# A change to a kernel

A Trainium2 kernel in Tile. Each change is traced through the code before it is run; then its result is given, and at the end why.

## The inputs

The reference program's inputs, by name, type and shape:

~~~text
x: float32 [16, 128, 1024]
ctx_4096: float32 [16, 128, 1024]
g_xattn: float32 [1]
g_ffn: float32 [1]
L0_xattn_Wq: float32 [1024, 1024]
L0_xattn_Wk: float32 [1024, 256]
L0_xattn_Wv: float32 [1024, 256]
L0_xattn_Wo: float32 [1024, 1024]
L0_ffn_W_gate: float32 [2752, 1024]
L0_ffn_W_up: float32 [2752, 1024]
L0_ffn_W_down: float32 [1024, 2752]
~~~

## The kernel

This version passes the check below.

~~~python
import math
from contextlib import ExitStack
import concourse.bass as bass
import concourse.tile as tile
from concourse import bass_isa, mybir
from concourse._compat import with_exitstack
from concourse.bass import ts
from concourse.masks import make_identity
F32 = mybir.dt.float32
F32R = mybir.dt.float32r
AF = mybir.ActivationFunctionType
ALU = mybir.AluOpType
PSUM = bass.MemoryType.PSUM
DRAM = bass.MemoryType.DRAM
P = 128
NTOK = 2048
D = 1024
KT = D // P
FF = 2752
NFT = 22
HALF = FF - 21 * P
KV = 8
G = 4
HD = 32
TB = 512
NBLK = NTOK // TB
BPB = TB // P
EPS = 1e-5
SCALE = 1.0 / math.sqrt(HD)
CHUNKS = (range(0, 8), range(8, 16), range(16, 22))
@with_exitstack
def flamingo_kernel(ctx: ExitStack, tc: tile.TileContext, x, ctxt, gx, gf, wqkv, wo, wgu, wd, out):
    nc = tc.nc
    def pool(name, side=None, space=None):
        kw = {"name": name, "bufs": 1}
        if side:
            kw["side"] = side
        if space:
            kw["space"] = space
        return tc.tile_pool(**kw)
    cst = ctx.enter_context(pool("cst", "left"))
    dr = ctx.enter_context(pool("dr", None, DRAM))
    psA = ctx.enter_context(pool("psA", None, PSUM))
    ap = ctx.enter_context(pool("ap", "left"))
    ident = cst.tile([P, P], F32, name="ident")
    make_identity(nc, ident)
    mhalf = cst.tile([P, 1], F32, name="mhalf")
    nc.gpsimd.memset(mhalf, -0.5)
    ones = cst.tile([P, KV], F32, name="ones")
    nc.gpsimd.memset(ones, 1.0)
    zeros = cst.tile([P, KV], F32, name="zeros")
    nc.gpsimd.memset(zeros, 0.0)
    gate = cst.tile([P, 2], F32, name="gate")
    nc.sync.dma_start(gate[:, 0:1], gx.partition_broadcast(P))
    nc.sync.dma_start(gate[:, 1:2], gf.partition_broadcast(P))
    tg = cst.tile([P, 2], F32, name="tg")
    nc.scalar.activation(tg, gate, AF.Tanh)
    qhd, qld, khd, kld, vd, x1d, xhd, xld = ([None] * NBLK for _ in range(8))
    for t in range(NBLK):
        qhd[t] = dr.tile([D, TB], F32, name=f"qhd{t}")
        qld[t] = dr.tile([D, TB], F32, name=f"qld{t}")
        khd[t] = dr.tile([KV * HD, TB], F32, name=f"khd{t}")
        kld[t] = dr.tile([KV * HD, TB], F32, name=f"kld{t}")
        vd[t] = dr.tile([TB, KV * 66], F32, name=f"vd{t}")
        x1d[t] = dr.tile([TB, D], F32, name=f"x1d{t}")
        xhd[t] = dr.tile([P, KT, TB], F32, name=f"xhd{t}")
        xld[t] = dr.tile([P, KT, TB], F32, name=f"xld{t}")
    def f32(a):
        return a.bitcast(F32)
    def split(h, l, src):
        nc.scalar.copy(h, src)
        nc.vector.tensor_tensor(l, src, f32(h), ALU.subtract)
    def mm3(ps, lh, ll, rh, rl, first, last):
        nc.tensor.matmul(ps, lh, rh, start=first, stop=False)
        nc.tensor.matmul(ps, lh, rl, start=False, stop=False)
        nc.tensor.matmul(ps, ll, rh, start=False, stop=last)
    def layernorm(sp, xt, xn):
        st = sp.tile([P, 2, 6], F32, name="bst", tag="bst", bufs=2)
        for i in range(2):
            nc.vector.bn_stats(st[:, i, :], xt[:, ts(i, 512)])
        mv = sp.tile([P, 2], F32, name="mv", tag="mv", bufs=2)
        nc.vector.bn_aggr(mv, st)
        ve = sp.tile([P, 1], F32, name="ve", tag="ve", bufs=2)
        nc.vector.tensor_scalar(ve, mv[:, 1:2], EPS, None, ALU.add)
        rs = sp.tile([P, 1], F32, name="rs", tag="rs", bufs=2)
        nc.gpsimd.tensor_tensor(rs, ve, mhalf, ALU.pow)
        nc.vector.tensor_scalar(xn, xt, mv[:, 0:1], rs, ALU.subtract, ALU.mult)
    def weight(sp, src, bufs=2, shape=(P, D)):
        raw = sp.tile([P, D], F32, name="wraw", tag="wraw", bufs=2)
        wh = sp.tile([P, D], F32R, name="wh", tag="wh", bufs=bufs)
        wl = sp.tile([P, D], F32R, name="wl", tag="wl", bufs=bufs)
        nc.sync.dma_start(raw, src)
        split(wh, wl, raw)
        return wh, wl
    def project(pp, t):
        ah = pp.tile([P, KT, TB], F32R, name="ah", tag="ah", bufs=2)
        al = pp.tile([P, KT, TB], F32R, name="al", tag="al", bufs=2)
        for k in range(KT):
            raw = pp.tile([P, TB], F32, name="craw", tag="craw", bufs=3)
            nc.sync.dma_start(raw, ctxt[ts(k, P), ts(t, TB)])
            split(ah[:, k, :], al[:, k, :], raw)
        for f in range(2):
            wh, wl = weight(pp, wqkv[8 + f])
            ps = psA.tile([P, TB], F32, name="mm", tag="mm", bufs=5)
            for k in range(KT):
                mm3(ps, wh[:, ts(k, P)], wl[:, ts(k, P)], ah[:, k, :], al[:, k, :], k == 0, k == KT - 1)
            eh = pp.tile([P, TB], F32R, name="eh", tag="eh", bufs=2)
            el = pp.tile([P, TB], F32R, name="el", tag="el", bufs=2)
            split(eh, el, ps)
            nc.sync.dma_start(khd[t][ts(f, P), :], f32(eh))
            nc.sync.dma_start(kld[t][ts(f, P), :], f32(el))
        wv = [weight(pp, wqkv[10 + i]) for i in range(2)]
        for b in range(BPB):
            ps = psA.tile([P, TB], F32, name="mm", tag="mm", bufs=5)
            for k in range(KT):
                wh, wl = wv[k // 4]
                s = ts(k % 4, 256)
                mm3(ps[:, :256], ah[:, k, ts(b, P)], al[:, k, ts(b, P)], wh[:, s], wl[:, s], k == 0, k == KT - 1)
            vt = pp.tile([P, KV, 66], F32R, name="vt", tag="vt", bufs=2)
            pv = ps[:, :256].rearrange("p (h d) -> p h d", d=HD)
            nc.scalar.copy(vt[:, :, 0:HD], pv)
            nc.vector.tensor_copy(vt[:, :, HD : HD + 1], ones.unsqueeze(2))
            nc.vector.tensor_copy(vt[:, :, 2 * HD + 1 :], zeros.unsqueeze(2))
            nc.vector.tensor_tensor(vt[:, :, HD + 1 : 2 * HD + 1], pv, f32(vt[:, :, 0:HD]), ALU.subtract)
            nc.sync.dma_start(vd[t][ts(b, P), :], f32(vt).rearrange("p h d -> p (h d)"))
        ah = pp.tile([P, KT, TB], F32R, name="ah", tag="ah", bufs=2)
        al = pp.tile([P, KT, TB], F32R, name="al", tag="al", bufs=2)
        for b in range(BPB):
            xt = pp.tile([P, D], F32, name="xt", tag="xt", bufs=2)
            nc.sync.dma_start(xt, x[ts(t * BPB + b, P), :])
            xn = pp.tile([P, D], F32, name="xn", tag="xn")
            layernorm(pp, xt, xn)
            for q in range(2):
                pt = psA.tile([P, 4, P], F32, name="tr", tag="tr", bufs=1)
                for i in range(4):
                    nc.tensor.transpose(pt[:, i, :], xn[:, ts(4 * q + i, P)], ident)
                s = (slice(None), slice(4 * q, 4 * q + 4), ts(b, P))
                split(ah[s], al[s], pt)
        for f in range(8):
            wh, wl = weight(pp, wqkv[f])
            ps = psA.tile([P, TB], F32, name="mm", tag="mm", bufs=5)
            for k in range(KT):
                mm3(ps, wh[:, ts(k, P)], wl[:, ts(k, P)], ah[:, k, :], al[:, k, :], k == 0, k == KT - 1)
            eh = pp.tile([P, TB], F32R, name="eh", tag="eh", bufs=2)
            el = pp.tile([P, TB], F32R, name="el", tag="el", bufs=2)
            split(eh, el, ps)
            nc.sync.dma_start(qhd[t][ts(f, P), :], f32(eh))
            nc.sync.dma_start(qld[t][ts(f, P), :], f32(el))
    def attend(wp, t):
        for b2 in range(BPB // 2):
            oh = ap.tile([P, KV, 2, P], F32R, name="oh", tag="oh")
            ol = ap.tile([P, KV, 2, P], F32R, name="ol", tag="ol")
            for bi in range(2):
                b = 2 * b2 + bi
                bt = ts(b, P)
                ks = ap.tile([96, KV, P], F32R, name="ks", tag="ks")
                kv_view = [a[t].rearrange("(h d) t -> d h t", d=HD)[:, :, bt] for a in (khd, kld)]
                nc.sync.dma_start(f32(ks[0:32]), kv_view[0])
                nc.sync.dma_start(f32(ks[32:64]), kv_view[1])
                nc.sync.dma_start(f32(ks[64:96]), kv_view[0])
                vt = ap.tile([P, KV, 66], F32R, name="vta", tag="vta", bufs=2)
                nc.sync.dma_start(f32(vt).rearrange("p h d -> p (h d)"), vd[t][bt, :])
                sums = ap.tile([P, 32], F32, name="sums", tag="sums")
                oraw = ap.tile([P, KV, P], F32, name="oraw", tag="oraw")
                for c in range(KV // 2):
                    qs = ap.tile([96, 2 * G, P], F32R, name="qs", tag="qs", bufs=2)
                    qv = [a[t].rearrange("(h d) t -> d h t", d=HD)[:, ts(c, 2 * G), bt] for a in (qhd, qld)]
                    nc.sync.dma_start(f32(qs[0:32]), qv[0])
                    nc.sync.dma_start(f32(qs[32:64]), qv[0])
                    nc.sync.dma_start(f32(qs[64:96]), qv[1])
                    dt_ = ap.tile([P, 2, TB], F32, name="dt", tag="dt", bufs=2)
                    for j in range(2):
                        ps = psA.tile([P, TB], F32, name="sc", tag="sc", bufs=1)
                        nc.tensor.matmul(ps, ks[:, 2 * c + j, :], qs[:, ts(j, G), :], start=True, stop=True)
                        ss = ap.tile([P, TB], F32, name="ss", tag="ss", bufs=2)
                        nc.scalar.copy(ss, ps)
                        mx = ap.tile([P, TB], F32, name="mx", tag="mx", bufs=2)
                        nc.gpsimd.partition_all_reduce(mx, ss, P, bass_isa.ReduceOp.max)
                        nc.vector.tensor_tensor(dt_[:, j, :], ss, mx, ALU.subtract)
                    nc.scalar.activation(dt_, dt_, AF.Exp, scale=SCALE)
                    ph = ap.tile([P, 2, TB], F32R, name="ph", tag="ph")
                    pl = ap.tile([P, 2, TB], F32R, name="pl", tag="pl")
                    split(ph, pl, dt_)
                    os_ = ap.tile([33, 2, TB], F32, name="os", tag="os", bufs=2)
                    for j in range(2):
                        po = psA.tile([P, TB], F32, name="av", tag="av", bufs=1)
                        h = 2 * c + j
                        nc.tensor.matmul(po[:33], vt[:, h, 0:33], ph[:, j, :], start=True, stop=False)
                        nc.tensor.matmul(po[:33], vt[:, h, 0:33], pl[:, j, :], start=False, stop=False)
                        nc.tensor.matmul(po[:33], vt[:, h, 33:66], ph[:, j, :], start=False, stop=True)
                        nc.scalar.copy(os_[:, j, :], po[:33])
                    for g in range(G):
                        nc.sync.dma_start(oraw[ts(g, HD), ts(c, 2), :], os_[0:32, :, ts(g, P)])
                    nc.sync.dma_start(sums[ts(c, 32), :], os_[32:33, :, :])
                rc = ap.tile([P, 32], F32, name="rc", tag="rc")
                nc.vector.reciprocal(rc, sums)
                rd = dr.tile([KV, G, P], F32, name="rd", tag="rd", bufs=2)
                nc.sync.dma_start(rd.rearrange("h g (a b) -> (h g a) b", b=32), rc)
                rr = ap.tile([P, KV, P], F32, name="rr", tag="rr")
                for g in range(G):
                    nc.sync.dma_start(rr[ts(g, HD)], rd[:, g, :].partition_broadcast(HD))
                nc.vector.tensor_tensor(oraw, oraw, rr, ALU.mult)
                split(oh[:, :, bi, :], ol[:, :, bi, :], oraw)
            x1 = [ap.tile([P, D], F32, name="x1", tag="x1", bufs=2) for _ in range(2)]
            for bi in range(2):
                nc.sync.dma_start(x1[bi], x[ts(t * BPB + 2 * b2 + bi, P), :])
            for dh in range(2):
                acc = [psA.tile([P, TB], F32, name="mm", tag="mm", bufs=5) for _ in range(2)]
                for u in range(4):
                    wh, wl = weight(wp, wo[2 * u : 2 * u + 2, :, ts(dh, TB)].rearrange("u p d -> p u d"), shape=(P, 2, TB))
                    for i in range(2):
                        kv = 2 * u + i
                        for bi in range(2):
                            mm3(acc[bi], oh[:, kv, bi, :], ol[:, kv, bi, :], wh[:, ts(i, TB)], wl[:, ts(i, TB)], kv == 0, kv == KV - 1)
                for bi in range(2):
                    s = x1[bi][:, ts(dh, TB)]
                    nc.vector.scalar_tensor_tensor(s, acc[bi], tg[:, 0:1], s, ALU.mult, ALU.add)
            for bi in range(2):
                b = 2 * b2 + bi
                nc.sync.dma_start(x1d[t][ts(b, P), :], x1[bi])
                xn = ap.tile([P, D], F32, name="xn2", tag="xn2")
                layernorm(ap, x1[bi], xn)
                for q in range(2):
                    pt = psA.tile([P, 4, P], F32, name="tr", tag="tr", bufs=1)
                    for i in range(4):
                        nc.tensor.transpose(pt[:, i, :], xn[:, ts(4 * q + i, P)], ident)
                    eh = ap.tile([P, 4, P], F32R, name="e2h", tag="e2h")
                    el = ap.tile([P, 4, P], F32R, name="e2l", tag="e2l")
                    split(eh, el, pt)
                    nc.sync.dma_start(xhd[t][:, ts(q, 4), ts(b, P)], f32(eh))
                    nc.sync.dma_start(xld[t][:, ts(q, 4), ts(b, P)], f32(el))
    def feed(fp, t):
        ah = fp.tile([P, KT, TB], F32R, name="fh", tag="fh")
        al = fp.tile([P, KT, TB], F32R, name="fl", tag="fl")
        for q in range(2):
            nc.sync.dma_start(f32(ah[:, ts(q, 4), :]), xhd[t][:, ts(q, 4), :])
            nc.sync.dma_start(f32(al[:, ts(q, 4), :]), xld[t][:, ts(q, 4), :])
        yr = fp.tile([P, BPB, D], F32, name="yr", tag="yr")
        nc.sync.dma_start(yr, x1d[t].rearrange("(b p) d -> p b d", p=P))
        def proj(unit):
            wh, wl = weight(fp, wgu[unit])
            ps = psA.tile([P, TB], F32, name="mm", tag="mm", bufs=5)
            for k in range(KT):
                mm3(ps, wh[:, ts(k, P)], wl[:, ts(k, P)], ah[:, k, :], al[:, k, :], k == 0, k == KT - 1)
            return ps
        for ci, chunk in enumerate(CHUNKS):
            hs = {}
            for f in chunk:
                n = P if f < 21 else HALF
                sg = fp.tile([P, TB], F32, name="sg", tag="sg", bufs=2)
                hh = fp.tile([P, TB], F32R, name="hh", tag="hh", bufs=9)
                hl = fp.tile([P, TB], F32R, name="hl", tag="hl", bufs=9)
                pg = proj(2 * f)
                nc.scalar.activation(sg[:n], pg[:n], AF.Silu)
                if f < 21:
                    pu = proj(2 * f + 1)
                    nc.vector.tensor_tensor(sg, pu, sg, ALU.mult)
                    split(hh, hl, sg)
                else:
                    up = fp.tile([P, TB], F32, name="up", tag="up")
                    nc.scalar.copy(up[:n], pg[n:])
                    nc.vector.tensor_tensor(sg[:n], up[:n], sg[:n], ALU.mult)
                    split(hh[:n], hl[:n], sg[:n])
                    nc.vector.tensor_copy(hh[n:], f32(hl[:n]))
                hs[f] = hh, hl
            fs = list(chunk)
            for dh in range(2):
                acc = [psA.tile([P, TB], F32, name="mm", tag="mm", bufs=5) for _ in range(BPB)]
                for u in range(0, len(fs), 2):
                    raw = fp.tile([P, D], F32, name="wraw", tag="wraw", bufs=2)
                    wh = fp.tile([P, D], F32R, name="wh", tag="wh", bufs=2)
                    wl = fp.tile([P, D], F32R, name="wl", tag="wl", bufs=2)
                    if fs[u + 1] < 21:
                        nc.sync.dma_start(
                            raw.rearrange("p (u d) -> p u d", u=2),
                            wd[ts(fs[u] // 2, 2 * P), ts(dh, TB)].rearrange("(u p) d -> p u d", p=P),
                        )
                    else:
                        nc.sync.dma_start(raw[:, :TB], wd[ts(fs[u], P), ts(dh, TB)])
                        for z in range(2):
                            nc.sync.dma_start(raw[ts(z, HALF), TB:], wd[21 * P :, ts(dh, TB)])
                    split(wh, wl, raw)
                    for i in range(2):
                        f = fs[u + i]
                        hh, hl = hs[f]
                        first, last = u + i == 0, u + i == len(fs) - 1
                        s = ts(i, TB)
                        for b in range(BPB):
                            if f < 21:
                                mm3(acc[b], hh[:, ts(b, P)], hl[:, ts(b, P)], wh[:, s], wl[:, s], first, last)
                            else:
                                nc.tensor.matmul(acc[b], hh[:, ts(b, P)], wh[:, s], start=first, stop=False)
                                nc.tensor.matmul(acc[b], hh[:HALF, ts(b, P)], wl[:HALF, s], start=False, stop=last)
                for b in range(BPB):
                    s = yr[:, b, ts(dh, TB)]
                    nc.vector.scalar_tensor_tensor(s, acc[b], tg[:, 1:2], s, ALU.mult, ALU.add)
                    if ci == len(CHUNKS) - 1:
                        nc.sync.dma_start(out[ts(t * BPB + b, P), ts(dh, TB)], s)
    with pool("pp", "right") as pp:
        project(pp, 0)
        attend(pp, 0)
        for t in range(1, NBLK):
            project(pp, t)
    with pool("fp", "right") as fp:
        for t in range(NBLK):
            if t + 1 < NBLK:
                attend(fp, t + 1)
            feed(fp, t)
def kernel(**inputs):
    import numpy as np
    import concourse.bacc as bacc
    from concourse.bass_utils import run_bass_kernel_spmd as run
    c = np.ascontiguousarray
    w = {k[3:]: np.asarray(v) for k, v in inputs.items() if k.startswith("L0_")}
    def units(a):
        return c(a.reshape(KT, P, -1, P).transpose(2, 1, 0, 3).reshape(-1, P, D))
    g, u = w["ffn_W_gate"].T, w["ffn_W_up"].T
    n = 21 * P
    gu = np.empty((43, P, D), np.float32)
    gu[0:42:2] = units(c(g[:, :n]))
    gu[1:42:2] = units(c(u[:, :n]))
    gu[42:] = units(np.concatenate([g[:, n:], u[:, n:]], axis=1))
    wv = w["xattn_Wv"].reshape(2, 4, P, 256).transpose(0, 2, 1, 3).reshape(2, P, D)
    arrays = {
        "in_x": c(np.asarray(inputs["x"]).reshape(NTOK, D)),
        "in_ctxt": c(np.asarray(inputs["ctx_4096"]).reshape(NTOK, D).T),
        "in_gx": c(np.asarray(inputs["g_xattn"]).reshape(1)),
        "in_gf": c(np.asarray(inputs["g_ffn"]).reshape(1)),
        "in_wqkv": np.concatenate([units(w["xattn_Wq"]), units(w["xattn_Wk"]), wv]),
        "in_wo": c(w["xattn_Wo"].reshape(KV, P, D)),
        "in_wgu": gu,
        "in_wd": c(w["ffn_W_down"].T),
    }
    nc = bacc.Bacc("TRN2", target_bir_lowering=False, num_devices=1)
    args = [nc.dram_tensor(k, a.shape, mybir.dt.from_np(a.dtype), kind="ExternalInput").ap() for k, a in arrays.items()]
    args.append(nc.dram_tensor("out_x", (NTOK, D), F32, kind="ExternalOutput").ap())
    with tile.TileContext(nc) as tc:
        flamingo_kernel(tc, *args)
    r = run(nc, [arrays], core_ids=[0])
    return r.results[0]["out_x"].reshape(16, P, D)
~~~

## The check

Each version is built for the chip and then run in the instruction-level simulator with its race detector on. The run must end, and the outputs must be finite and agree with the reference within bounds. A version can fail by a data race, a semaphore race, a deadlock, NaN or inf, wrong values, a read of memory that it has not written, or a refusal by the build. The simulator fills memory that was never written with NaN and refuses most reads of bytes that still belong to an earlier tile. Tile gives a tile its slot at its first write; tiles of one tag take their slots in the order in which the code first writes them, while other ready work may be reordered; a deadlock over slots is found when the kernel is built.

## Change 1, to the kernel above

~~~diff
--- before.py
+++ after.py
@@ -27,7 +27,7 @@
 BPB = TB // P
 EPS = 1e-5
 SCALE = 1.0 / math.sqrt(HD)
-CHUNKS = (range(0, 8), range(8, 16), range(16, 22))
+CHUNKS = (range(0, 6), range(6, 12), range(12, 18), range(18, 22))
 @with_exitstack
 def flamingo_kernel(ctx: ExitStack, tc: tile.TileContext, x, ctxt, gx, gf, wqkv, wo, wgu, wd, out):
     nc = tc.nc
@@ -85,10 +85,10 @@
         rs = sp.tile([P, 1], F32, name="rs", tag="rs", bufs=2)
         nc.gpsimd.tensor_tensor(rs, ve, mhalf, ALU.pow)
         nc.vector.tensor_scalar(xn, xt, mv[:, 0:1], rs, ALU.subtract, ALU.mult)
-    def weight(sp, src, bufs=2, shape=(P, D)):
-        raw = sp.tile([P, D], F32, name="wraw", tag="wraw", bufs=2)
-        wh = sp.tile([P, D], F32R, name="wh", tag="wh", bufs=bufs)
-        wl = sp.tile([P, D], F32R, name="wl", tag="wl", bufs=bufs)
+    def weight(sp, src, pre="w", bufs=2):
+        raw = sp.tile([P, D], F32, name=pre + "raw", tag=pre + "raw", bufs=bufs)
+        wh = sp.tile([P, D], F32R, name=pre + "h", tag=pre + "h", bufs=bufs)
+        wl = sp.tile([P, D], F32R, name=pre + "l", tag=pre + "l", bufs=bufs)
         nc.sync.dma_start(raw, src)
         split(wh, wl, raw)
         return wh, wl
@@ -101,7 +101,7 @@
             split(ah[:, k, :], al[:, k, :], raw)
         for f in range(2):
             wh, wl = weight(pp, wqkv[8 + f])
-            ps = psA.tile([P, TB], F32, name="mm", tag="mm", bufs=5)
+            ps = psA.tile([P, TB], F32, name="mm", tag="mm", bufs=4)
             for k in range(KT):
                 mm3(ps, wh[:, ts(k, P)], wl[:, ts(k, P)], ah[:, k, :], al[:, k, :], k == 0, k == KT - 1)
             eh = pp.tile([P, TB], F32R, name="eh", tag="eh", bufs=2)
@@ -111,7 +111,7 @@
             nc.sync.dma_start(kld[t][ts(f, P), :], f32(el))
         wv = [weight(pp, wqkv[10 + i]) for i in range(2)]
         for b in range(BPB):
-            ps = psA.tile([P, TB], F32, name="mm", tag="mm", bufs=5)
+            ps = psA.tile([P, TB], F32, name="mm", tag="mm", bufs=4)
             for k in range(KT):
                 wh, wl = wv[k // 4]
                 s = ts(k % 4, 256)
@@ -131,14 +131,14 @@
             xn = pp.tile([P, D], F32, name="xn", tag="xn")
             layernorm(pp, xt, xn)
             for q in range(2):
-                pt = psA.tile([P, 4, P], F32, name="tr", tag="tr", bufs=1)
+                pt = psA.tile([P, 4, P], F32, name="ao", tag="ao", bufs=2)
                 for i in range(4):
                     nc.tensor.transpose(pt[:, i, :], xn[:, ts(4 * q + i, P)], ident)
                 s = (slice(None), slice(4 * q, 4 * q + 4), ts(b, P))
                 split(ah[s], al[s], pt)
         for f in range(8):
             wh, wl = weight(pp, wqkv[f])
-            ps = psA.tile([P, TB], F32, name="mm", tag="mm", bufs=5)
+            ps = psA.tile([P, TB], F32, name="mm", tag="mm", bufs=4)
             for k in range(KT):
                 mm3(ps, wh[:, ts(k, P)], wl[:, ts(k, P)], ah[:, k, :], al[:, k, :], k == 0, k == KT - 1)
             eh = pp.tile([P, TB], F32R, name="eh", tag="eh", bufs=2)
@@ -161,7 +161,7 @@
                 vt = ap.tile([P, KV, 66], F32R, name="vta", tag="vta", bufs=2)
                 nc.sync.dma_start(f32(vt).rearrange("p h d -> p (h d)"), vd[t][bt, :])
                 sums = ap.tile([P, 32], F32, name="sums", tag="sums")
-                oraw = ap.tile([P, KV, P], F32, name="oraw", tag="oraw")
+                oraw = ap.tile([P, KV, P], F32, name="big", tag="big", bufs=2)
                 for c in range(KV // 2):
                     qs = ap.tile([96, 2 * G, P], F32R, name="qs", tag="qs", bufs=2)
                     qv = [a[t].rearrange("(h d) t -> d h t", d=HD)[:, ts(c, 2 * G), bt] for a in (qhd, qld)]
@@ -196,7 +196,7 @@
                 nc.vector.reciprocal(rc, sums)
                 rd = dr.tile([KV, G, P], F32, name="rd", tag="rd", bufs=2)
                 nc.sync.dma_start(rd.rearrange("h g (a b) -> (h g a) b", b=32), rc)
-                rr = ap.tile([P, KV, P], F32, name="rr", tag="rr")
+                rr = ap.tile([P, KV, P], F32, name="big", tag="big", bufs=2)
                 for g in range(G):
                     nc.sync.dma_start(rr[ts(g, HD)], rd[:, g, :].partition_broadcast(HD))
                 nc.vector.tensor_tensor(oraw, oraw, rr, ALU.mult)
@@ -205,9 +205,9 @@
             for bi in range(2):
                 nc.sync.dma_start(x1[bi], x[ts(t * BPB + 2 * b2 + bi, P), :])
             for dh in range(2):
-                acc = [psA.tile([P, TB], F32, name="mm", tag="mm", bufs=5) for _ in range(2)]
+                acc = [psA.tile([P, TB], F32, name="ao", tag="ao", bufs=2) for _ in range(2)]
                 for u in range(4):
-                    wh, wl = weight(wp, wo[2 * u : 2 * u + 2, :, ts(dh, TB)].rearrange("u p d -> p u d"), shape=(P, 2, TB))
+                    wh, wl = weight(ap, wo[2 * u : 2 * u + 2, :, ts(dh, TB)].rearrange("u p d -> p u d"), "o", 1)
                     for i in range(2):
                         kv = 2 * u + i
                         for bi in range(2):
@@ -218,10 +218,10 @@
             for bi in range(2):
                 b = 2 * b2 + bi
                 nc.sync.dma_start(x1d[t][ts(b, P), :], x1[bi])
-                xn = ap.tile([P, D], F32, name="xn2", tag="xn2")
+                xn = ap.tile([P, D], F32, name="big", tag="big", bufs=2)
                 layernorm(ap, x1[bi], xn)
                 for q in range(2):
-                    pt = psA.tile([P, 4, P], F32, name="tr", tag="tr", bufs=1)
+                    pt = psA.tile([P, 4, P], F32, name="ao", tag="ao", bufs=2)
                     for i in range(4):
                         nc.tensor.transpose(pt[:, i, :], xn[:, ts(4 * q + i, P)], ident)
                     eh = ap.tile([P, 4, P], F32R, name="e2h", tag="e2h")
@@ -239,7 +239,7 @@
         nc.sync.dma_start(yr, x1d[t].rearrange("(b p) d -> p b d", p=P))
         def proj(unit):
             wh, wl = weight(fp, wgu[unit])
-            ps = psA.tile([P, TB], F32, name="mm", tag="mm", bufs=5)
+            ps = psA.tile([P, TB], F32, name="mm", tag="mm", bufs=4)
             for k in range(KT):
                 mm3(ps, wh[:, ts(k, P)], wl[:, ts(k, P)], ah[:, k, :], al[:, k, :], k == 0, k == KT - 1)
             return ps
@@ -248,8 +248,8 @@
             for f in chunk:
                 n = P if f < 21 else HALF
                 sg = fp.tile([P, TB], F32, name="sg", tag="sg", bufs=2)
-                hh = fp.tile([P, TB], F32R, name="hh", tag="hh", bufs=9)
-                hl = fp.tile([P, TB], F32R, name="hl", tag="hl", bufs=9)
+                hh = fp.tile([P, TB], F32R, name="hh", tag="hh", bufs=7)
+                hl = fp.tile([P, TB], F32R, name="hl", tag="hl", bufs=7)
                 pg = proj(2 * f)
                 nc.scalar.activation(sg[:n], pg[:n], AF.Silu)
                 if f < 21:
@@ -265,7 +265,7 @@
                 hs[f] = hh, hl
             fs = list(chunk)
             for dh in range(2):
-                acc = [psA.tile([P, TB], F32, name="mm", tag="mm", bufs=5) for _ in range(BPB)]
+                acc = [psA.tile([P, TB], F32, name="mm", tag="mm", bufs=4) for _ in range(BPB)]
                 for u in range(0, len(fs), 2):
                     raw = fp.tile([P, D], F32, name="wraw", tag="wraw", bufs=2)
                     wh = fp.tile([P, D], F32R, name="wh", tag="wh", bufs=2)
~~~

### Trace

1. The diff, hunk by hunk.
 - `CHUNKS`: three ranges of 8, 8 and 6 become four of 6, 6, 6 and 4.
 - `weight`: `shape` goes and `pre="w"` arrives. The tags are now `pre + "raw"`, `pre + "h"`, `pre + "l"`, all three with `bufs=bufs`.
 - `project`: PSUM tag `mm` goes from 5 to 4 slots. The transpose tile `pt` moves from `tr` (1) to `ao` (2).
 - `attend`: `oraw` moves to tag `big` with 2 slots, and so does `rr`.
 - `attend`: `acc` moves from `mm` to `ao`. The `wo` load becomes `weight(ap, ..., "o", 1)`, so both its pool and its tags change.
 - `attend`: `xn` moves from `xn2` to `big`, and `pt` from `tr` to `ao`.
 - `feed`: `mm` goes to 4 slots in `proj` and `acc`. `hh` and `hl` go from 9 to 7 slots.

2. `CHUNKS` coverage. The ranges give 0..5, 6..11, 12..17 and 18..21, which is all 22 units once. The lengths 6, 6, 6, 4 are even, so `fs[u + 1]` exists. Each start is even, so `ts(fs[u] // 2, 2 * P)` begins at row `fs[u] * 128`. The last pair is (20, 21), and 21 takes the `else` branch as before. `ci == len(CHUNKS) - 1` is ci = 3, the chunk that stores `out`. `first` and `last` follow `len(fs)`. The indexing is right.

3. Do 7 slots of `hh` and `hl` hold a chunk? At most six are live through both `dh` passes. The seventh serves the first unit of the next chunk. The eighth tile's write waits for release of the first, whose last readers are matmuls already earlier in code. No cycle here.

4. PSUM count. `mm` 4 + `ao` 2 + `sc` 1 + `av` 1 = 8 banks. The Trainium skill's PSUM page gives 8 banks of 2 KiB per partition. Each `[P, TB]` or `[P, 4, P]` fp32 tile is 2,048 bytes, exactly one bank. It fits.

5. Can `mm` with 4 slots starve? In `feed`, `pg` and `pu` hold two banks until Silu and the multiply. Then the four `acc[b]` take four, each after an older projection is consumed. Their matmuls need `hh`, `hl`, `wh`, `wl`, but no fifth `mm` tile. At dh = 1 each new accumulator waits for a dh = 0 `scalar_tensor_tensor`, which needs only `yr`, `tg` and the finished bank. This completes.

6. Can `ao` starve? In `attend`, `acc[0]` and `acc[1]` take both slots. At dh = 1 they follow the two evacuations. The `pt` tiles come after both, one per q, freed by `split(eh, el, pt)`. In `project` one `pt` is live at a time, with room for a second. No tile of `ao` needs a third.

7. `big`, 2 slots of 4,096 bytes. The order of first writes per b2 is oraw(0), rr(0), oraw(1), rr(1), xn(0), xn(1). `oraw` is written by the DMAs from `os_`, and `rr` by its broadcast DMAs. Both are needed together at `nc.vector.tensor_tensor(oraw, oraw, rr, ALU.mult)`: two tiles, two slots. oraw(1) waits for rr(0), released after the multiply, and rr(1) for oraw(0), released after its split. The `xn` tiles come afterwards. It closes.

8. `weight(ap, ..., "o", 1)` as strings. `pre + "raw"` is `"oraw"`, `pre + "h"` is `"oh"`, `pre + "l"` is `"ol"`. Does pool `ap` already hold such tags? `"oraw"` does not clash, since the old user is now `big`. For the others, the top of the b2 loop still reads `oh = ap.tile([P, KV, 2, P], F32R, name="oh", tag="oh")` and likewise `ol` with `tag="ol"`. The diff leaves both lines alone. The pool is made with `"bufs": 1`, and `weight` passes 1. So attention output and weight high part share one slot of 8,192 bytes (the larger size), and the low parts share another.

9. Trace t = 0, b2 = 0. Attention's `oh` gets the only `"oh"` slot at `split(oh[:, :, bi, :], ol[:, :, bi, :], oraw)` with bi = 0, and is filled further at bi = 1. Its last readers are `mm3(acc[bi], oh[:, kv, bi, :], ol[:, kv, bi, :], wh[:, ts(i, TB)], wl[:, ts(i, TB)], ...)` for dh = 0..1, u = 0..3, so it is released only after the last of them.
 At dh = 0, u = 0, `weight` allocates `wh` with tag `"oh"`. Its first write is `nc.scalar.copy(h, src)` inside `split(wh, wl, raw)`, after the `raw` DMA lands in `"oraw"`. That copy needs the slot attention's `oh` holds. The slot is freed only after matmuls that read this very `wh`, beginning with kv = 0. The copy waits for the matmul, and the matmul waits for the copy.

10. Could anything break that cycle? Reordering cannot: the dependency of `mm3` on `wh` is real data, and the release of `oh` depends on every accessor. A second slot would be needed, and neither call asks for one. The same holds for `ol` against `wl`. It does not depend on timing, and it arises in the very first `attend(pp, 0)`.

11. Could the build run out of SBUF first? `ap` loses `oraw`, `rr`, `xn2` (12,288 bytes) and gains `big` (8,192) and the weight `oraw` (4,096); the `oh` and `ol` slots stay 8,192 each. Net change: zero. For the `pp` phase the sum is: `ap` data tags 90,496, `pp` 120,960 (`ah`/`al` 65,536, `craw` 6,144, weights 24,576, `eh`/`el` 8,192, `vt` 4,224, `xt` 8,192, `xn` 4,096), small statistics tiles padded to 32 bytes 320 + 320, constants 672. That is 212,768 bytes against about 208 KiB (about 212,800). In the `fp` phase `hh` and `hl` shrink by 8,192. Space fits.

12. Operand legality. The `wo` source is `[P, 2, TB]` while `raw` is `[P, D]`. Both have 1,024 elements per partition in the same order, and the old `shape` argument was never used in the body, so the DMA is what it was. Nothing new is refused there.

13. Weighing. Chunks, PSUM tags, `big` and space hold. The tag strings `"oh"` and `"ol"` built by the prefix collide with the live attention output tiles in a one-slot tag, on every schedule. The forecast is a slot deadlock found when the kernel is built, before any value is computed.

Verdict before the run: it deadlocks (chance of passing: 3 in 100).

### Result

The version deadlocked.

~~~text
DeadlockException: Deadlock detected!
Tile oraw_1153 (needed by I-1156, InstDMACopy from kernel.py::92) is waiting for a slot of tag 'oraw' (without tag= or offset=, a tile's tag is its name) of pool 'ap' (bufs=1); all of that tag's slots are held by oraw_1135.
Tile x1_1715 (needed by I-1717, InstDMACopy from kernel.py::206) is waiting for a slot of tag 'x1' (without tag= or offset=, a tile's tag is its name) of pool 'ap' (bufs=2); all of that tag's slots are held by x1_1129, x1_1130.
Tile xn_2214 (needed by I-2224, InstTensorScalarPtr from kernel.py::87) is waiting for a slot of tag 'xn' (without tag= or offset=, a tile's tag is its name) of pool 'pp' (bufs=1); all of that tag's slots are held by xn_2187.
Tile xt_2266 (needed by I-2267, InstDMACopy from kernel.py::130) is waiting for a slot of tag 'xt' (without tag= or offset=, a tile's tag is its name) of pool 'pp' (bufs=2); all of that tag's slots are held by xt_2212, xt_2239.
Tile oh_1136 (needed by I-1139, InstTensorCopy from kernel.py::71) is waiting for a slot of tag 'oh' (without tag= or offset=, a tile's tag is its name) of pool 'ap' (bufs=1); all of that tag's slots are held by oh_767.
Tile av_1473 (needed by I-1474, InstMatmult from kernel.py::188) is waiting for a slot of tag 'av' (without tag= or offset=, a tile's tag is its name) of pool 'psA' (bufs=1); all of that tag's slots are held by av_1468.
Tile os_1467 (needed by I-1472, InstTensorCopy from kernel.py::191) is waiting for a slot of tag 'os' (without tag= or offset=, a tile's tag is its name) of pool 'ap' (bufs=2); all of that tag's slots are held by os_1387, os_1427.
Tile ph_1503 (needed by I-1505, InstTensorCopy from kernel.py::71) is waiting for a slot of tag 'ph' (without tag= or offset=, a tile's tag is its name) of pool 'ap' (bufs=1); all of that tag's slots are held by ph_1463.
[cut]
~~~

## Trying a fix

Step 9 found this fault. oh_767 is the attention output and oh_1136 the first weight's high part, stuck at line 71. oraw_1135 is that weight's raw tile, which oraw_1153, the next weight's load at line 92, awaits.

~~~diff
--- before.py
+++ after.py
@@ -208,5 +208,5 @@
                 acc = [psA.tile([P, TB], F32, name="ao", tag="ao", bufs=2) for _ in range(2)]
                 for u in range(4):
-                    wh, wl = weight(ap, wo[2 * u : 2 * u + 2, :, ts(dh, TB)].rearrange("u p d -> p u d"), "o", 1)
+                    wh, wl = weight(ap, wo[2 * u : 2 * u + 2, :, ts(dh, TB)].rearrange("u p d -> p u d"), "p", 1)
                     for i in range(2):
                         kv = 2 * u + i
~~~

Prefix "p" puts the weight parts in the slots of `ph` and `pl`, whose last readers, the `po` matmuls, need no weight. Each is 4,096 bytes and `praw` replaces `oraw`, so the total stays 212,768 of about 212,800; two fresh weight tags would add 8,192 and overflow. The risk is a hidden fault in the shared tags `big` and `ao`, but no more than two tiles of either are live at once. Chance of passing: 91 in 100.

The patched version passed the check.

The run confirms the tag clash as the cause, and the patch cures it; the patched version was not run on a chip. The 220,960-byte overflow with two fresh tags is arithmetic that no run tested. The patch gives up an overlap: the first `wo` weight parts wait for the last `po` matmuls, and the next `ph` and `pl` wait for the last `wo` matmuls.

## Why change 1 failed

The message shows that tiles of one tag in one pool share its slots, and Tile frees a slot only after every accessor of the tile in it. A one-slot tag therefore cannot serve two different tiles that the same `mm3` reads. Before the change the `wo` weights used the tags `wh` and `wl` in pool `wp`, apart from the attention output in `ap`.

On a chip. The build stops while the instructions are being ordered, so no program exists and nothing reaches a chip.

The trace in hindsight. Step 8 decided it by spelling out the prefixed strings and finding the unchanged `oh` and `ol` lines; step 9 turned that into the cycle. Step 11 also mattered for the repair: its sum recounts to 90,496 + 120,960 + 640 + 672 = 212,768 bytes against about 212,800, which leaves only some tens of bytes. The eight PSUM banks in step 4 and the 8,192-byte shrink of `hh` and `hl` also hold. The failing run settles the tag clash only. The patched version keeps the new `mm`, `ao` and `big` tags and passed with them, which agrees with steps 5 to 7.

To carry over. When a helper starts to build tag names from a prefix, or is pointed at another pool, write out each resulting string and look for it among that pool's existing tags. For a match, check whether any use of a tile holding a slot needs the new tile, directly or through other work; if every slot of the tag is held in that way, the build deadlocks.
